# A change to a kernel

A Trainium2 kernel in Tile. Each change is traced through the code before it is run; then its result is given, and at the end why.

## The kernel

This version passes the check below. Parts that the changes do not touch are left out, as marked.

~~~python
from contextlib import ExitStack
import concourse.bass as bass
import concourse.tile as tile
from concourse import mybir
from concourse._compat import with_exitstack
from concourse.masks import make_identity
F32 = mybir.dt.float32
BF16 = mybir.dt.bfloat16
I32 = mybir.dt.int32
AF = mybir.ActivationFunctionType
ALU = mybir.AluOpType
AX = mybir.AxisListType
PSUM = bass.MemoryType.PSUM
P = 128
NEG = -1.0e30
MAGIC = 12582912.0
QMAX = 127.0
EPS = 1e-5
@with_exitstack
def decoder_layer(
    ctx: ExitStack,
    tc: tile.TileContext,
# ... lines 23 to 41 left out
):
    nc = tc.nc
    B, S, D = x.shape
    SK = ctx_in.shape[1]
    FF = w_gate.shape[0]
    NT = S // P
    NC = D // P
    H, HD, SL = 16, 16, 32
    NP = 2
    NS = 2
    NJ = 4
    NH = 2
    HT = NT // NH
    HS = S // NH
    NF = (FF + P - 1) // P
    FR = [min(P, FF - i * P) for i in range(NF)]
    QSCALE = 1.0 / HD**0.5
    const = ctx.enter_context(tc.tile_pool(name="const", bufs=1))
    xpool = ctx.enter_context(tc.tile_pool(name="xpool", bufs=1))
    fw = ctx.enter_context(tc.tile_pool(name="fw", bufs=1))
    small = ctx.enter_context(tc.tile_pool(name="small", bufs=3))
    xb = [xpool.tile([P, NT, D], F32, name=f"x{b}", tag=f"x{b}") for b in range(B)]
    def load_x(b, hf):
        nc.sync.dma_start(
            out=xb[b][:, hf * HT : (hf + 1) * HT, :],
            in_=x[b, hf * HS : (hf + 1) * HS, :].rearrange("(t p) d -> p t d", p=P),
        )
    w_pool = ctx.enter_context(tc.tile_pool(name="w_pool", bufs=1))
    w_s = w_pool.tile([P, NC, 3 * D], F32, name="w_s")
    wo_s = w_pool.tile([P, NC, D], F32, name="wo_s")
# ... lines 72 to 77 left out
        for hf in range(NH):
            load_x(b, hf)
    ident = const.tile([P, P], F32, name="ident")
    make_identity(nc, ident)
    ident_bf = const.tile([P, P], BF16, name="ident_bf")
    nc.vector.tensor_copy(ident_bf, ident)
    nokey = const.tile([P, 1], F32, name="nokey")
    neghalf = const.tile([P, NT], F32, name="neghalf")
    nc.gpsimd.memset(neghalf, -0.5)
    magic = const.tile([P, 1], F32, name="magic")
    nc.gpsimd.memset(magic, MAGIC)
    sig = []
    for i, clip in enumerate((clip_x, clip_down)):
        sg = const.tile([P, 1], F32, name=f"sig{i}")
# ... lines 92 to 96 left out
    mv3 = const.tile([P, B, NT, 2], F32, name="mv3")
    rs3 = const.tile([P, B, NT], F32, name="rs3")
    xmax = const.tile([P, B * NT], F32, name="xmax")
    wgT = fw.tile([P, NC, FF], BF16, name="wgT")
    wuT = fw.tile([P, NC, FF], BF16, name="wuT")
    wdT = fw.tile([P, NF, D], BF16, name="wdT")
    gsc = fw.tile([P, NF], F32, name="gsc")
    usc = fw.tile([P, NF], F32, name="usc")
    dsc = fw.tile([P, NC], F32, name="dsc")
    dsc_row = fw.tile([P, D], F32, name="dsc_row")
    nc.gpsimd.memset(gsc, 0.0)
    nc.gpsimd.memset(usc, 0.0)
    def rstd_of(mv, r):
        n = mv.shape[1]
        ve = small.tile([P, NT], F32, name="ve")[:, :n]
        nc.vector.tensor_scalar(ve, mv[:, :, 1], EPS, None, ALU.add)
        r0 = small.tile([P, NT], F32, name="r0")[:, :n]
        nc.gpsimd.tensor_tensor(r0, ve, neghalf[:, :n], ALU.pow)
        a = small.tile([P, NT], F32, name="nra")[:, :n]
        nc.vector.tensor_tensor(a, r0, r0, ALU.mult)
        c = small.tile([P, NT], F32, name="nrc")[:, :n]
        nc.vector.scalar_tensor_tensor(c, a, -0.5, ve, ALU.mult, ALU.mult)
        nc.vector.scalar_tensor_tensor(r, c, 1.5, r0, ALU.add, ALU.mult)
    def half_stats(b, hf, mv):
        st = small.tile([P, HT, 6], F32, name="bnst")
        for i in range(HT):
            t = hf * HT + i
            nc.vector.bn_stats(st[:, i, :], xb[b][:, t, :])
            nc.vector.bn_aggr(mv[:, t, :], st[:, i, :])
    with ExitStack() as att:
        att.enter_context(tc.manual_schedule(engines=None))
        wp = att.enter_context(tc.tile_pool(name="wp", bufs=1))
        stage = att.enter_context(tc.tile_pool(name="stage", bufs=2))
        work = att.enter_context(tc.tile_pool(name="work", bufs=2))
        ps_b = att.enter_context(tc.tile_pool(name="ps_b", bufs=8, space=PSUM))
        def bank(name):
            return ps_b.tile([P, 512], F32, name=name, tag="b")
        rows, qrows, onerow = [], [], []
        for o in range(NS):
            m = wp.tile([P, 1], F32, name=f"rows{o}")
            w = wp.tile([P, 1], F32, name=f"onerow{o}")
            for dst, first, n in ((m, o * HD, HD), (w, (1 - o) * HD, 1)):
                at = stage.tile([P, NJ, HD], F32, name="at", tag="stage")
                nc.gpsimd.memset(at, 0.0)
                nc.gpsimd.affine_select(
# ... lines 142 to 144 left out
                    fill=1.0,
                    base=-first,
                    pattern=[[-SL, NJ], [-1, n]],
                    channel_multiplier=1,
                )
                nc.vector.tensor_reduce(dst, at, AX.XY, ALU.max)
            q = wp.tile([P, 1], F32, name=f"qrows{o}")
            nc.vector.tensor_scalar(q, m, QSCALE, None, ALU.mult)
            rows.append(m)
            qrows.append(q)
            onerow.append(w)
        ones = wp.tile([1, P], F32, name="ones")
        nc.gpsimd.memset(ones, 1.0)
        f = stage.tile([P, 2, P], F32, name="cb_f", tag="stage")
# ... lines 159 to 168 left out
        cown = wp.tile([P, 2, P], BF16, name="cown")
        nc.vector.tensor_copy(cown, f)
        def slot_of(v, h):
            return v.rearrange("p h e -> p (h e)")[:, h * (HD + 1) : h * (HD + 1) + SL]
        vtiles = []
        for i in range(5):
            t = wp.tile([P, 2, H + 1, HD + 1], F32, name=f"vt{i}")
            nc.gpsimd.memset(t, 1.0)
            vtiles.append(t)
        turn = {"v": 0}
        def next_of(key, tiles):
            turn[key] += 1
            return tiles[(turn[key] - 1) % len(tiles)]
        wq_s, wk_s, wv_s = (w_s[:, :, i * D : (i + 1) * D] for i in range(3))
        wq_x = wp.tile([P, NC, D], F32, name="wq_x")
        wo_x = wp.tile([P, NC, D], F32, name="wo_x")
        kx = wp.tile([P, NP, NS, B * SK], F32, name="kx")
        vx = wp.tile([SK, B, H + 1, HD + 1], F32, name="vx")
        mb_n = wp.tile([P, NT, SK], BF16, name="mb_n")
        mb_t = wp.tile([SK, S], BF16, name="mb_t")
        bq_p = wp.tile([P, NP, NS], F32, name="bq_p")
        bk_p = wp.tile([P, NP, NS], F32, name="bk_p")
        bv_r = wp.tile([1, D], F32, name="bv_r")
        bo_b = wp.tile([P, D], F32, name="bo_b")
        def prep_cross():
            wx, cT, raws = {}, [], {}
            def load_biases():
                with nc.allow_non_contiguous_dma(reason="256-element biases"):
                    for name, src in (("q", bq), ("k", bk)):
                        raws[name] = small.tile([P, NP], F32, name="raw_b")
                        nc.sync.dma_start(out=raws[name], in_=src.rearrange("(g p) -> p g", p=P))
                nc.sync.dma_start(out=bv_r, in_=bv.rearrange("(o d) -> o d", o=1))
                nc.sync.dma_start(out=bo_b, in_=bo.partition_broadcast(P))
            def biases():
                for name, dst, by, plus in (("q", bq_p, qrows, None), ("k", bk_p, rows, onerow)):
                    for o in range(NS):
                        nc.vector.tensor_scalar(dst[:, :, o], raws[name], by[o], None, ALU.mult)
                        if plus is not None:
                            nc.vector.tensor_scalar(
                                dst[:, :, o], dst[:, :, o], plus[o], None, ALU.add
                            )
            def transposed(w, name, dst=None):
                def load():
                    raws[name] = stage.tile([P, NC, D], F32, name="raw_w", tag="stage")
                    nc.sync.dma_start(out=raws[name], in_=w.rearrange("(c p) i -> p c i", p=P))
                def turn():
                    wx[name] = dst
                    if dst is None:
                        wx[name] = work.tile([P, NC, D], F32, name=name, tag="wkv", bufs=1)
                    for ic in range(NC):
# ... lines 219 to 225 left out
                        nc.vector.tensor_copy(wx[name][:, ic, :], ps[:, 0:D])
                return [load, turn]
            def load_context():
                raws["c"] = stage.tile([SK, B, D], F32, name="craw", tag="stage")
                nc.sync.dma_start(out=raws["c"], in_=ctx_in.rearrange("b k d -> k b d"))
            def context():
                for c in range(NC):
                    t = work.tile([P, B, SK], F32, name="cT", tag="cT", bufs=2)
                    ps = bank("ps_c")
                    for b in range(B):
                        nc.tensor.transpose(
                            ps[:, b * SK : (b + 1) * SK],
                            raws["c"][:, b, c * P : (c + 1) * P],
                            ident[:SK, :SK],
                        )
                    nc.vector.tensor_copy(t.rearrange("p b k -> p (b k)"), ps[:, : B * SK])
                    cT.append(t)
            def keys():
                for g in range(NP):
# ... lines 245 to 262 left out
            def vals(b0, clear=False):
                if clear:
                    nc.gpsimd.memset(vx, 1.0)
                for b in range(b0, b0 + 2):
                    ps = bank("ps_vx")
                    for c in range(NC):
# ... lines 269 to 274 left out
                        )
                    nc.tensor.matmul(ps[:SK, :D], ones[:, :SK], bv_r, start=False, stop=True)
                    nc.vector.tensor_copy(
                        vx[:, b, 0:H, 0:HD], ps[:SK, :D].rearrange("p (h d) -> p h d", d=HD)
                    )
            def load_mask():
                raws["m"] = stage.tile([P, NT, SK], I32, name="mraw", tag="stage")
                nc.sync.dma_start(out=raws["m"], in_=mask.rearrange("(t p) k -> p t k", p=P))
            def mask_bias():
                nc.vector.tensor_scalar(mb_n, raws["m"], 0.0, NEG, ALU.is_equal, ALU.mult)
                best = small.tile([P, NT], F32, name="best")
                nc.vector.tensor_reduce(best, mb_n, AX.X, ALU.max)
                least = raws["l"] = small.tile([P, 1], F32, name="least")
                nc.vector.tensor_reduce(least, best, AX.X, ALU.min)
                nc.vector.tensor_scalar(least, least, -NEG, None, ALU.mult)
                nc.vector.tensor_tensor(least, least, least, ALU.subtract)
                raws["w"] = stage.tile([P, P], F32, name="allones", tag="stage")
                nc.gpsimd.memset(raws["w"], 1.0)
            def mask_T():
                ps = ps_b.tile([P, NT, P], BF16, name="ps_m", tag="b")
                for t in range(NT):
                    nc.tensor.transpose(ps[:SK, t, :], mb_n[:, t, :], ident_bf)
                nc.vector.tensor_copy(mb_t, ps[:SK].rearrange("p t q -> p (t q)"))
                ps = bank("ps_nk")
                nc.tensor.matmul(ps[:, 0:1], raws["w"], raws["l"], start=True, stop=True)
                nc.vector.tensor_copy(nokey, ps[:, 0:1])
            return [
                [load_biases, biases],
                transposed(Wk, "wk_x"),
                [load_context, context],
                [keys],
                transposed(Wv, "wv_x"),
                [lambda: vals(0, True), lambda: vals(2)],
                [load_mask, mask_bias, mask_T],
                transposed(Wq, "wq_x", wq_x),
                transposed(Wo, "wo_x", wo_x),
            ]
        def quantise_rows(raw, rows, scale_out, q):
            a = small.tile([P, 1], F32, name="wamax")
            nc.vector.tensor_reduce(a[:rows], raw, AX.X, ALU.max, apply_absolute_value=True)
            nc.vector.tensor_scalar(scale_out, a[:rows], 1.0 / QMAX, None, ALU.mult)
            inv = small.tile([P, 1], F32, name="winv")
            nc.vector.reciprocal(inv[:rows], scale_out)
            nc.vector.tensor_scalar(raw, raw, inv[:rows], MAGIC, ALU.mult, ALU.add)
            nc.vector.tensor_scalar(raw, raw, MAGIC + QMAX, MAGIC - QMAX - 1.0, ALU.min, ALU.max)
            nc.vector.tensor_scalar(q, raw, -MAGIC, None, ALU.add)
        def prep_ffn():
            def rows_of(w, dst, sc, f):
                n = FR[f]
                kept = {}
                def load():
                    kept["raw"] = stage.tile([P, D], F32, name="raw_f", tag="stage")
                    nc.sync.dma_start(out=kept["raw"][:n], in_=w[f * P : f * P + n, :])
                def quant():
                    kept["q"] = stage.tile([P, D], BF16, name="q_f", tag="stage_q")
                    quantise_rows(kept["raw"][:n], n, sc[:n, f : f + 1], kept["q"][:n])
                def turn():
                    ps = ps_b.tile([P, NC, P], BF16, name="ps_f", tag="b")
                    for c in range(NC):
                        nc.tensor.transpose(
                            ps[:, c, :n], kept["q"][:n, c * P : (c + 1) * P], ident_bf[:n, :n]
                        )
                    nc.vector.tensor_copy(dst[:, :, f * P : f * P + n], ps[:, :, :n])
                return [load, quant, turn]
            def down(c):
                kept = {}
                def load():
                    kept["raw"] = stage.tile([P, FF], F32, name="raw_d", tag="stage")
                    nc.sync.dma_start(out=kept["raw"], in_=w_down[c * P : (c + 1) * P, :])
                def quant():
                    kept["q"] = stage.tile([P, FF], BF16, name="q_d", tag="stage_q")
                    quantise_rows(kept["raw"], P, dsc[:, c : c + 1], kept["q"])
                    kept["w"] = stage.tile([P, P], F32, name="wide", tag="stage")
                    nc.vector.tensor_copy(kept["w"], dsc[:, c : c + 1].to_broadcast([P, P]))
                def turn():
                    ps = ps_b.tile([P, NF, P], BF16, name="ps_d", tag="b")
                    for f in range(NF):
                        n = FR[f]
                        nc.tensor.transpose(ps[:n, f, :], kept["q"][:, f * P : f * P + n], ident_bf)
                    full = FF // P
                    nc.vector.tensor_copy(
                        wdT[:, :full, c * P : (c + 1) * P], ps[:, :full, :]
                    )
                    if full < NF:
                        n = FR[-1]
                        nc.vector.tensor_copy(wdT[:n, full, c * P : (c + 1) * P], ps[:n, full, :])
                    ps = bank("ps_ds")
                    nc.tensor.transpose(ps[:, :P], kept["w"], ident)
                    nc.vector.tensor_copy(dsc_row[:, c * P : (c + 1) * P], ps[:, :P])
                return [load, quant, turn]
            pieces = []
            for w, dst, sc in ((w_gate, wgT, gsc), (w_up, wuT, usc)):
                for f in range(NF):
                    pieces.append(rows_of(w, dst, sc, f))
            return pieces + [down(c) for c in range(NC)]
        class Job:
            def __init__(self, kind, b):
                self.kind, self.b = kind, b
                self.xn, self.xnT, self.vs, self.q, self.k = {}, {}, {}, {}, {}
                self.aN, self.aT, self.mx, self.pts, self.av = {}, {}, {}, {}, {}
        def stats(job, hf):
            if hf == 0:
                job.mv = small.tile([P, NT, 2], F32, name="mv")
                job.rs = small.tile([P, NT], F32, name="rs")
            ts = slice(hf * HT, (hf + 1) * HT)
            half_stats(job.b, hf, job.mv)
            rstd_of(job.mv[:, ts, :], job.rs[:, ts])
        def normed(job, hf, tiles):
            eng = nc.vector if job is jobs[0] else nc.gpsimd
            for i in tiles:
                t = hf * HT + i
                xn = work.tile([P, D], F32, name="xn", tag="xn", bufs=4)
                job.xn[hf, i] = xn
                eng.tensor_scalar(
                    xn,
                    xb[job.b][:, t, :],
                    job.mv[:, t, 0:1],
                    job.rs[:, t : t + 1],
                    ALU.subtract,
                    ALU.mult,
                )
        def normed_T(job, hf):
            xnT = work.tile([P, NC, HS], F32, name="xnT", tag="xnT", bufs=4)
            for c in range(NC):
# ... lines 399 to 403 left out
                if c == 0:
                    nc.vector.tensor_copy(xnT[:, c, :], ps)
                else:
                    nc.scalar.copy(xnT[:, c, :], ps)
            job.xnT[hf] = xnT
        def add_bias(job, hf):
            xs = xb[job.b][:, hf * HT : (hf + 1) * HT, :]
            nc.gpsimd.tensor_tensor(
                xs, xs, bo_b.unsqueeze(1).to_broadcast([P, HT, D]), ALU.add
            )
        def values(job, t2):
            v = next_of("v", vtiles)
            ps = bank("ps_v")
            for i in range(2):
                t = t2 * 2 + i
                for c in range(NC):
                    nc.tensor.matmul(
# ... lines 421 to 426 left out
            nc.scalar.copy(v[:, :, 0:H, 0:HD], ps.rearrange("p (i h d) -> p i h d", i=2, d=HD))
            job.vs[t2] = v
        def project(job, g, which, hf):
            out = job.q if which == "q" else job.k
            w = wq_x if job.kind == "X" else (wq_s if which == "q" else wk_s)
            if hf == 0:
                for o in range(NS):
                    out[g, o] = work.tile([P, S], F32, name=which, tag="qk", bufs=8)
# ... lines 435 to 443 left out
            for o in range(NS):
                dst = out[g, o][:, hf * HS : (hf + 1) * HS]
                if job.kind == "X":
                    nc.scalar.activation(
                        dst, ps, AF.Identity, bias=bq_p[:, g, o : o + 1], scale=qrows[o]
                    )
                elif which == "q":
                    nc.scalar.activation(dst, ps, AF.Copy, scale=qrows[o])
                else:
                    nc.scalar.activation(dst, ps, AF.Identity, bias=onerow[o], scale=rows[o])
        def max_bias(job, g, o, u):
            if u == 0:
                job.mx[g, o] = work.tile([P, NJ, NT], F32, name="mx", tag="mx", bufs=3)
            job.nb = banks = [bank("sc_n") for _ in range(NJ)]
            for j in range(NJ):
                if job.kind == "S":
                    nc.tensor.matmul(
                        banks[j].rearrange("p (i a k) -> p i a k", i=2, a=2)[:, :, 1, :],
                        ident_bf,
                        cown,
                        start=True,
                        stop=True,
                        skip_group_check=True,
                    )
                else:
                    nc.tensor.matmul(
                        banks[j][:, : HT * SK],
                        ident_bf,
                        mb_n[:, u * HT : (u + 1) * HT, :].rearrange("p t k -> p (t k)"),
                        start=True,
                        stop=False,
                    )
        def maxima(job, g, o, u):
            q, mx, banks = job.q[g, o], job.mx[g, o], job.nb
            if job.kind == "S":
                k = job.k[g, o]
                for i in range(2):
                    t = 2 * u + i
                    k0 = max(t - 1, 0)
                    n = (t + 1 - k0) * P
                    for j in range(NJ):
                        r = slice(j * SL, (j + 1) * SL)
                        nc.tensor.matmul(
                            banks[j][:, (i + 1) * 2 * P - n : (i + 1) * 2 * P],
                            q[r, t * P : (t + 1) * P],
                            k[r, k0 * P : k0 * P + n],
                            start=False,
                            stop=True,
                            skip_group_check=True,
                        )
                tiles = 2
            else:
                k = kx[:, g, o, job.b * SK : (job.b + 1) * SK]
                banks = [t[:, : HT * SK] for t in banks]
                for i in range(HT):
                    t = u * HT + i
                    for j in range(NJ):
                        r = slice(j * SL, (j + 1) * SL)
                        nc.tensor.matmul(
                            banks[j][:, i * SK : (i + 1) * SK],
# ... lines 504 to 509 left out
            for j in range(NJ):
                if job.kind == "S" and u == 0:
                    parts = ((0, 1, banks[j][:, P : 2 * P]), (1, 2, banks[j][:, 2 * P :]))
                else:
                    parts = ((tiles * u, tiles * (u + 1), banks[j]),)
                for a, b, scores in parts:
                    nc.vector.tensor_reduce(
                        mx[:, j, a:b],
                        scores.rearrange("p (i k) -> p i k", i=b - a),
                        AX.X,
                        ALU.max,
                        negate=True,
                    )
        def put_maxima(job, g, o):
            ps = bank("ps_mx")
            nc.tensor.transpose(
                ps[: NJ * NT, :P], job.mx[g, o].rearrange("p j t -> p (j t)"), ident
            )
            mxT = work.tile([NJ * NT, P], F32, name="mxT", tag="mxT", bufs=2)
            nc.scalar.copy(mxT, ps[: NJ * NT, :P])
            for j in range(NJ):
                row = j * SL + (1 - o) * HD
                nc.sync.dma_start(
                    out=job.q[g, o][row : row + 1, :],
                    in_=mxT[j * NT : (j + 1) * NT, :],
                )
        def weight_bias(job, g, o, u):
            job.tb = banks = [bank("sc_t") for _ in range(NJ)]
            if job.kind == "X":
                s = slice(u * HS, (u + 1) * HS)
                for j in range(NJ):
                    nc.tensor.matmul(
                        banks[j][:SK], ident_bf[:SK, :SK], mb_t[:, s], start=True, stop=False
                    )
        def weights(job, g, o, u):
            q, banks = job.q[g, o], job.tb
            if job.kind == "S":
                k = job.k[g, o]
                w = 0
                for i in range(2):
                    t = 2 * u + i
                    n = min(2 * P, S - t * P)
                    for j in range(NJ):
                        r = slice(j * SL, (j + 1) * SL)
                        nc.tensor.matmul(
                            banks[j][:, w : w + n],
                            k[r, t * P : (t + 1) * P],
                            q[r, t * P : t * P + n],
                            start=True,
                            stop=True,
                        )
                    w += n
                for j in range(NJ):
                    pt = work.tile([P, 2, 2, P], F32, name="pt", tag="pt", bufs=16)
                    nc.scalar.activation(
                        pt.rearrange("p i a q -> p (i a q)")[:, :w], banks[j][:, :w], AF.Exp
                    )
                    nc.gpsimd.affine_select(
                        out=pt[:, :, 0, :],
                        in_=pt[:, :, 0, :],
                        compare_op=ALU.is_ge,
                        fill=0.0,
                        base=0,
                        pattern=[[0, 2], [1, P]],
                        channel_multiplier=-1,
                    )
                    job.pts[g, o, j, u] = pt
            else:
                k = kx[:, g, o, job.b * SK : (job.b + 1) * SK]
                s = slice(u * HS, (u + 1) * HS)
                for j in range(NJ):
                    r = slice(j * SL, (j + 1) * SL)
                    nc.tensor.matmul(banks[j][:SK], k[r, :], q[r, s], start=False, stop=True)
                for j in range(NJ):
                    pt = work.tile([SK, HS], F32, name="ptx", tag="pt", bufs=16)
                    nc.scalar.activation(pt, banks[j][:SK], AF.Exp)
                    job.pts[g, o, j, u] = pt
        def weighted_values(job, g, o, hf):
            ps = bank("ps_av")
            heads = [2 * NJ * g + 2 * j + o for j in range(NJ)]
            if job.kind == "S":
                t0 = hf * HT
                for kb in range(max(t0 - 1, 0), t0 + HT):
                    a0, a1 = max(kb, t0), min(kb + 2, t0 + HT)
                    for j in range(NJ):
                        nc.tensor.matmul(
                            ps[j * SL : (j + 1) * SL, (a0 - t0) * P : (a1 - t0) * P],
                            slot_of(job.vs[kb // 2][:, kb % 2], heads[j]),
                            job.pts[g, o, j, kb // 2][:, kb % 2, a0 - kb : a1 - kb, :],
                            start=(kb == max(t0 - 1, 0)),
                            stop=True,
                            skip_group_check=True,
                        )
            else:
                for j in range(NJ):
                    nc.tensor.matmul(
                        ps[j * SL : (j + 1) * SL, :],
                        slot_of(vx[:, job.b], heads[j]),
                        job.pts[g, o, j, hf],
                        start=True,
                        stop=True,
                    )
            job.av[g, o, hf] = work.tile([P, HS], F32, name="o_sb", tag="o_sb", bufs=1)
            nc.vector.transpose(job.av[g, o, hf], ps)
        def normalise(job, g, o, hf):
            if o == 0:
                job.aN[g, hf] = work.tile([P, HS], F32, name="aN", tag="aN", bufs=2)
            on = job.av[g, o, hf].rearrange("p (s e) -> p s e", e=SL)
            rec = small.tile([P, HS // SL, 1], F32, name="rec")
            nc.vector.reciprocal(rec, on[:, :, HD : HD + 1])
            aN = job.aN[g, hf].rearrange("p (s e) -> p s e", e=SL)
            nc.vector.tensor_tensor(
                aN[:, :, o * HD : (o + 1) * HD],
                on[:, :, 0:HD],
                rec.to_broadcast([P, HS // SL, HD]),
                ALU.mult,
            )
            if o == NS - 1:
                if g == 0:
                    job.aT[hf] = work.tile([P, NC, HS], F32, name="aT", tag="aT", bufs=3)
                nc.vector.transpose(job.aT[hf][:, g, :], job.aN[g, hf])
        def out_project(job, hf, t2):
            w = wo_x if job.kind == "X" else wo_s
            ps = bank("ps_op").rearrange("p (i d) -> p i d", i=2)
            for i in range(2):
                t = t2 * 2 + i
                for c in range(NC):
                    nc.tensor.matmul(
                        ps[:, i, :],
                        job.aT[hf][:, c, t * P : (t + 1) * P],
                        w[:, c, :],
                        start=(c == 0),
                        stop=(c == NC - 1),
                    )
            t0 = hf * HT + 2 * t2
            xs = xb[job.b][:, t0 : t0 + 2, :]
            nc.vector.tensor_tensor(xs, xs, ps, ALU.add)
        def third_norm(b, hf):
            ts = slice(hf * HT, (hf + 1) * HT)
            half_stats(b, hf, mv3[:, b, :, :])
            rstd_of(mv3[:, b, ts, :], rs3[:, b, ts])
            ends = small.tile([P, 2, HT], F32, name="ends")
            nc.vector.tensor_reduce(ends[:, 0, :], xb[b][:, ts, :], AX.X, ALU.max)
            nc.vector.tensor_reduce(ends[:, 1, :], xb[b][:, ts, :], AX.X, ALU.min)
            nc.vector.tensor_tensor(
                ends,
                ends,
                mv3[:, b, ts, 0].unsqueeze(1).to_broadcast([P, 2, HT]),
                ALU.subtract,
            )
            big = small.tile([P, HT], F32, name="big")
            nc.vector.scalar_tensor_tensor(
                big, ends[:, 1, :], -1.0, ends[:, 0, :], ALU.mult, ALU.max
            )
            nc.vector.tensor_tensor(
                xmax[:, b * NT + hf * HT : b * NT + (hf + 1) * HT], big, rs3[:, b, ts], ALU.mult
            )
        jobs = [Job(k, int(b)) for k, b in ("S0", "S1", "S2", "X0", "S3", "X1", "X2", "X3")]
        units, starts = [], {}
        for job in jobs:
            for g in range(NP):
                for o in range(NS):
                    starts[job, g, o] = len(units)
                    n = NT // 2 if job.kind == "S" else NH
                    units += [(job, g, o, u) for u in range(n)]
        LEAD = 5
        N = len(units)
        first, last = -LEAD - 2, N + 8
        tasks = []
        values_of, added, side, puts = {}, {}, {}, {}
        def task(a, by, cost, fn, *args):
            tasks.append((a, by, len(tasks), cost, fn, args))
        def beside(slot, fn, *args):
            side.setdefault(max(slot, first - 1), []).append((fn, args))
        def project_all(job, g, hf, a, by):
            for which in ("q", "k") if job.kind == "S" else ("q",):
                task(a, by, 1.0, project, job, g, which, hf)
        for job in jobs:
            S_ = job.kind == "S"
            t0 = starts[job, 0, 0]
            n0 = t0 - LEAD
            m = NT // 2 if S_ else NH
            for hf in range(NH):
                if job is jobs[0]:
                    at = first - 1
                    beside(at, stats, job, hf)
                    beside(at, normed, job, hf, range(HT))
                    task(first, first + hf, 0.6, normed_T, job, hf)
                    project_all(job, 0, hf, first, first + 1 + 2 * hf)
                elif S_:
                    at = n0 - 9 + 2 * hf
                    beside(at, stats, job, hf)
                    for i in range(0, HT, 2):
                        beside(at + 1 + i // 2, normed, job, hf, (i, i + 1))
                    task(at + 3, n0 - 3 + 2 * hf, 0.6, normed_T, job, hf)
                    project_all(job, 0, hf, at + 4, n0 - 1 + 2 * hf)
                else:
                    at = max(n0 - 7 + hf, added[job.b, hf] + 1)
                    beside(at, stats, job, hf)
                    beside(at + 1, normed, job, hf, range(HT))
                    beside(at + 1, add_bias, job, hf)
                    task(at + 2, n0 - 3 + hf, 0.6, normed_T, job, hf)
                    project_all(job, 0, hf, at + 2, n0 - 1 + hf)
                g = NP - 1
                n = starts[job, g, 0] - LEAD
                if S_:
                    project_all(job, g, hf, max(t0, first), n - 1 + 2 * hf)
                else:
                    project_all(job, g, hf, n - 4, n - 1 + hf)
            for g in range(NP):
                for o in range(NS):
                    tau = starts[job, g, o]
                    puts.setdefault(tau + m - LEAD, []).append((job, g, o))
                    for hf in range(NH):
                        at = tau + (hf + 1) * m // NH + 1
                        values_of.setdefault(at, []).append((job, g, o, hf))
            if S_:
                for t2 in range(NT // 2):
                    a, by = ((-3, -1), (-1, 1), (2, 4), (2, 4))[t2]
                    task(t0 + a, t0 + by, 1.0, values, job, t2)
            for hf in range(NH):
                end = tau + (hf + 1) * m // NH + 2
                for t2 in range(HT // 2):
                    task(end, end + 1 + 2 * t2, 1.0, out_project, job, hf, t2)
                added[job.b, hf] = end + 3
        x0 = starts[jobs[3], 0, 0] - LEAD
        for i, piece in enumerate(prep_cross()):
            at = 1 + 3 * i
            for j, fn in enumerate(piece):
                task(at + j, at + j, 0.3, fn)
        for i, (load, quant, put) in enumerate(prep_ffn()):
            at = x0 + 4 + 3 * i
            beside(at, load)
            beside(at + 1, quant)
            task(at + 3, at + 3, 0.2, put)
        for fn, args in side.pop(first - 1):
            fn(*args)
        for slot in range(first, last):
            now = units[slot] if 0 <= slot < N else None
            ahead = units[slot + LEAD] if 0 <= slot + LEAD < N else None
            for args in values_of.get(slot, ()):
                weighted_values(*args)
                normalise(*args)
            spent = 0.0
            cap = 1.15 if now and ahead else 2.3
            while True:
                ready = [t for t in tasks if t[0] <= slot]
                if not ready:
                    break
                t = min(ready, key=lambda t: (t[1], t[2]))
                if t[1] > slot and spent + t[3] > cap:
                    break
                tasks.remove(t)
                spent += t[3]
                t[4](*t[5])
                if t[4] is out_project:
                    job, hf, t2 = t[5]
                    if t2 == HT // 2 - 1:
                        assert slot < added[job.b, hf] + 1
                        if job.kind == "X":
                            beside(slot, third_norm, job.b, hf)
            for args in puts.get(slot, ()):
                put_maxima(*args)
            if ahead:
                max_bias(*ahead)
                if now and now[0].kind == "X":
                    weight_bias(*now)
                maxima(*ahead)
            if now:
                if not (ahead and now[0].kind == "X"):
                    weight_bias(*now)
                weights(*now)
            for fn, args in side.pop(slot, ()):
                fn(*args)
        assert not tasks and not side, (tasks, side)
    with ExitStack() as ffn:
        fp = ffn.enter_context(tc.tile_pool(name="fp", bufs=1))
        fwk = ffn.enter_context(tc.tile_pool(name="fwk", bufs=2))
        ps_f = ffn.enter_context(tc.tile_pool(name="ps_f", bufs=8, space=PSUM))
        warm = small.tile([P, 1], F32, name="warm")
        nc.scalar.activation(warm, sig[0], AF.Silu)
        def act_scale(maxima, sg, name):
            col = small.tile([P, 1], F32, name="gcol")
            nc.vector.tensor_reduce(col, maxima, AX.X, ALU.max)
            wide = fwk.tile([P, P], F32, name="gwide")
            nc.vector.tensor_copy(wide, col.to_broadcast([P, P]))
            ps = ps_f.tile([P, P], F32, name="ps_gm", tag="b")
            nc.tensor.transpose(ps, wide, ident)
            top = small.tile([P, 1], F32, name="gtop")
            nc.vector.tensor_reduce(top, ps, AX.X, ALU.max)
            scale = fp.tile([P, 1], F32, name=f"s_{name}")
            nc.vector.tensor_scalar(scale, top, sg, 1.0 / QMAX, ALU.mult, ALU.mult)
            inv = fp.tile([P, 1], F32, name=f"i_{name}")
            nc.vector.reciprocal(inv, scale)
            return scale, inv
        hT = fp.tile([P, NF, B * S], F32, name="hT")
        NB = B * S // HS
        hmax = fp.tile([P, NB + NF - 1], F32, name="hmax")
        nc.vector.memset(hmax, 0.0)
        sx, ix = act_scale(xmax, sig[0], "x")
        ax = fp.tile([P, B, NT], F32, name="ax")
        nc.vector.tensor_scalar(ax, rs3, ix, None, ALU.mult)
        cx = fp.tile([P, B, NT], F32, name="cx")
        nc.vector.scalar_tensor_tensor(cx, mv3[:, :, :, 0], -1.0, ax, ALU.mult, ALU.mult)
        def quantised_x(n):
            b, hf = divmod(n, NH)
            v = fwk.tile([P, HT, D], F32, name="v")
# ... lines 817 to 825 left out
            xq = fwk.tile([P, HT, D], BF16, name="xq")
            xqT = fwk.tile([P, NC, HS], BF16, name="xqT")
            ps = ps_f.tile([P, NC, HS], BF16, name="ps_x", tag="b")
            nc.vector.tensor_scalar(v, v, QMAX, -QMAX - 1.0, ALU.min, ALU.max)
            nc.vector.tensor_scalar(xq, v, MAGIC, -MAGIC, ALU.add, ALU.add)
            for i in range(HT):
# ... lines 832 to 835 left out
            nc.vector.tensor_copy(xqT, ps)
            return xqT
        def gate_up(n, xqT):
            s = slice(n * HS, (n + 1) * HS)
            if FR[-1] < P:
                nc.gpsimd.memset(hT[FR[-1] :, NF - 1, s], 0.0)
            for f in range(NF):
                r = FR[f]
                fs = slice(f * P, f * P + r)
                pg = ps_f.tile([P, HS], F32, name="pg", tag="b")
                pu = ps_f.tile([P, HS], F32, name="pu", tag="b")
# ... lines 847 to 851 left out
                act = fwk.tile([P, HS], F32, name="act", bufs=3)
# ... lines 853 to 856 left out
                if n == NB - 1:
                    nc.vector.tensor_reduce(
                        hmax[:r, n + f : n + f + 1],
                        hT[:r, f, s],
                        AX.X,
                        ALU.max,
                        apply_absolute_value=True,
                    )
            if n < NB - 1:
                nc.vector.tensor_reduce(
                    hmax[:, n : n + 1], hT[:, :, s], AX.XY, ALU.max, apply_absolute_value=True
                )
        xqT = quantised_x(0)
        nc.vector.tensor_scalar(gsc, gsc, sx, None, ALU.mult)
        nc.vector.tensor_scalar(usc, usc, sx, None, ALU.mult)
        for n in range(NB):
            after = quantised_x(n + 1) if n + 1 < NB else None
            gate_up(n, xqT)
            xqT = after
        sh, ih = act_scale(hmax, sig[1], "h")
        def quantised_h(q, t0, nt):
            t = hT[:, :, t0 * P : (t0 + nt) * P]
            nc.scalar.activation(t, t, AF.Identity, bias=magic, scale=ih)
            nc.vector.tensor_scalar(q, t, -MAGIC, QMAX, ALU.add, ALU.min)
            nc.vector.tensor_scalar(q, q, -QMAX - 1.0, None, ALU.max)
        def down(q, t0, nt):
            for t2 in range(nt // 2):
                po = ps_f.tile([P, 2, D], F32, name="po", tag="b")
                for i in range(2):
                    s = slice((t2 * 2 + i) * P, (t2 * 2 + i + 1) * P)
                    for f in range(NF):
                        r = FR[f]
# ... lines 889 to 894 left out
                        )
                b, t = divmod(t0 + 2 * t2, NT)
                y = fwk.tile([P, 2, D], F32, name="y", bufs=3)
                nc.vector.tensor_tensor(
                    y, po, dsc_row.unsqueeze(1).to_broadcast([P, 2, D]), ALU.mult
                )
                last = t0 + 2 * t2 + 2 == B * NT
                (nc.vector if last else nc.gpsimd).tensor_tensor(
                    y, y, xb[b][:, t : t + 2, :], ALU.add
                )
# ... lines 905 to 907 left out
        parts = [(0, 2), (2, 2)] + [(i * HT, HT) for i in range(1, NB)]
        ahead = []
        for i, (t0, nt) in enumerate(parts):
            q = fwk.tile([P, NF, nt * P], BF16, name="hq", tag=f"hq{nt}", bufs=2)
            quantised_h(q, t0, nt)
            if i == 0:
                nc.vector.tensor_scalar(dsc_row, dsc_row, sh, nokey, ALU.mult, ALU.add)
            ahead.append((q, t0, nt))
            if len(ahead) == 2:
                down(*ahead.pop(0))
        down(*ahead.pop(0))
_INS = [
    "x",
# ... lines 921 to 938 left out
_OUTS = [((4, 1024, 256), "float32")]
def kernel(**inputs):
# ... lines 941 to 945 left out
    nc = _bacc.Bacc("TRN2", target_bir_lowering=False, num_devices=1)
    arrays, args = {}, []
    for name in _INS:
        a = _np.ascontiguousarray(inputs[name])
        arrays[f"in_{name}_dram"] = a
        args.append(
            nc.dram_tensor(
                f"in_{name}_dram", a.shape, _mybir.dt.from_np(a.dtype), kind="ExternalInput"
            ).ap()
        )
    for i, (shape, dtype) in enumerate(_OUTS):
        dt = _mybir.dt.from_np(_np.dtype(dtype))
        args.append(nc.dram_tensor(f"out_{i}_dram", shape, dt, kind="ExternalOutput").ap())
    with _tile.TileContext(nc) as tc:
        decoder_layer(tc, *args)
    r = _run(nc, [arrays], core_ids=[0])
    return r.results[0]["out_0_dram"]
~~~

## The check

Each version is built for the chip and then run in the instruction-level simulator with its race detector on. The run must end, and the outputs must be finite and agree with the reference within bounds. A version can fail by a data race, a semaphore race, a deadlock, NaN or inf, wrong values, a read of memory that it has not written, or a refusal by the build. The simulator fills memory that was never written with NaN and refuses most reads of bytes that still belong to an earlier tile. Tile gives a tile its slot at its first write; tiles of one tag take their slots in the order in which the code first writes them, while other ready work may be reordered; a deadlock over slots is found when the kernel is built. The race detector takes semaphore waits and drains, with what follows from them, as order. Queue order serves between TensorE's matmuls and transposes, except in the row-tile case below; on another engine it does not order a compute instruction's write after an earlier compute instruction's read, whatever the distance. It also counts as data races, when nothing orders them, two engines on one PSUM bank and 32-partition quadrant, reads included; two matmuls from different row tiles of one tiling mode into one bank and quadrant; and two Pool instructions in which different Q7 cores both read or both write the same 16 partitions, the cores being counted from each operand's start partition. A wait on an engine's compute instruction covers its earlier compute instructions. Most reads of SBUF or PSUM bytes last written under another tensor's name are refused, padding included.

## Change 1, to the kernel above

~~~diff
--- before.py
+++ after.py
@@ -644,10 +644,12 @@
             t0 = hf * HT + 2 * t2
             xs = xb[job.b][:, t0 : t0 + 2, :]
             nc.vector.tensor_tensor(xs, xs, ps, ALU.add)
-        def third_norm(b, hf):
+        def third_stats(b, hf):
             ts = slice(hf * HT, (hf + 1) * HT)
             half_stats(b, hf, mv3[:, b, :, :])
             rstd_of(mv3[:, b, ts, :], rs3[:, b, ts])
+        def third_max(b, hf):
+            ts = slice(hf * HT, (hf + 1) * HT)
             ends = small.tile([P, 2, HT], F32, name="ends")
             nc.vector.tensor_reduce(ends[:, 0, :], xb[b][:, ts, :], AX.X, ALU.max)
             nc.vector.tensor_reduce(ends[:, 1, :], xb[b][:, ts, :], AX.X, ALU.min)
@@ -676,46 +678,59 @@
         N = len(units)
         first, last = -LEAD - 2, N + 8
         tasks = []
-        values_of, added, side, puts = {}, {}, {}, {}
+        beside = []
+        values_of, added, puts = {}, {}, {}
         def task(a, by, cost, fn, *args):
             tasks.append((a, by, len(tasks), cost, fn, args))
-        def beside(slot, fn, *args):
-            side.setdefault(max(slot, first - 1), []).append((fn, args))
-        def project_all(job, g, hf, a, by):
-            for which in ("q", "k") if job.kind == "S" else ("q",):
+        def aside(a, by, cost, fn, *args):
+            beside.append((a, by, len(beside), cost, fn, args))
+        def next_in(queue, slot, spent, cap):
+            ready = [t for t in queue if t[0] <= slot]
+            if not ready:
+                return None
+            t = min(ready, key=lambda t: t[1:3])
+            if t[1] > slot and spent and spent + t[3] > cap:
+                return None
+            queue.remove(t)
+            return t
+        def project_all(job, g, hf, *when):
+            for which, (a, by) in zip(("q", "k") if job.kind == "S" else ("q",), when):
                 task(a, by, 1.0, project, job, g, which, hf)
-        for job in jobs:
+        for j, job in enumerate(jobs):
             S_ = job.kind == "S"
             t0 = starts[job, 0, 0]
             n0 = t0 - LEAD
             m = NT // 2 if S_ else NH
             for hf in range(NH):
-                if job is jobs[0]:
-                    at = first - 1
-                    beside(at, stats, job, hf)
-                    beside(at, normed, job, hf, range(HT))
+                if j == 0:
+                    stats(job, hf)
+                    normed(job, hf, range(HT))
                     task(first, first + hf, 0.6, normed_T, job, hf)
-                    project_all(job, 0, hf, first, first + 1 + 2 * hf)
+                    by = first + 1 + 2 * hf
+                    project_all(job, 0, hf, (first, by), (first, by))
                 elif S_:
                     at = n0 - 9 + 2 * hf
-                    beside(at, stats, job, hf)
+                    aside(at - 4, at, 2.1, stats, job, hf)
                     for i in range(0, HT, 2):
-                        beside(at + 1 + i // 2, normed, job, hf, (i, i + 1))
-                    task(at + 3, n0 - 3 + 2 * hf, 0.6, normed_T, job, hf)
-                    project_all(job, 0, hf, at + 4, n0 - 1 + 2 * hf)
+                        aside(at + 1 + i // 2, at + 1 + i // 2, 0.0, normed, job, hf, (i, i + 1))
+                    task(at + 3, at + 3, 0.6, normed_T, job, hf)
+                    by = n0 - 2 + 2 * hf
+                    project_all(job, 0, hf, (at + 4, by), (at + 4, by + 1))
                 else:
-                    at = max(n0 - 7 + hf, added[job.b, hf] + 1)
-                    beside(at, stats, job, hf)
-                    beside(at + 1, normed, job, hf, range(HT))
-                    beside(at + 1, add_bias, job, hf)
-                    task(at + 2, n0 - 3 + hf, 0.6, normed_T, job, hf)
-                    project_all(job, 0, hf, at + 2, n0 - 1 + hf)
+                    there = added[job.b, hf] + 1
+                    at = max(n0 - 8 + 2 * hf, there)
+                    aside(max(at - 4, there), at, 2.1, stats, job, hf)
+                    aside(at + 1, at + 1, 0.0, normed, job, hf, range(HT))
+                    aside(at + 1, at + 1, 0.0, add_bias, job, hf)
+                    task(at + 2, at + 2, 0.6, normed_T, job, hf)
+                    project_all(job, 0, hf, (at + 2, n0 - 1 + hf))
                 g = NP - 1
                 n = starts[job, g, 0] - LEAD
                 if S_:
-                    project_all(job, g, hf, max(t0, first), n - 1 + 2 * hf)
+                    a = t0 if j else first
+                    project_all(job, g, hf, (a, t0 + 2 * hf), (a, t0 + 2 * hf + 1))
                 else:
-                    project_all(job, g, hf, n - 4, n - 1 + hf)
+                    project_all(job, g, hf, (n - 4, n - 1 + hf))
             for g in range(NP):
                 for o in range(NS):
                     tau = starts[job, g, o]
@@ -725,25 +740,32 @@
                         values_of.setdefault(at, []).append((job, g, o, hf))
             if S_:
                 for t2 in range(NT // 2):
-                    a, by = ((-3, -1), (-1, 1), (2, 4), (2, 4))[t2]
+                    a, by = ((-3, -1), (-1, 1), (3, 3), (4, 4))[t2]
                     task(t0 + a, t0 + by, 1.0, values, job, t2)
+            then = jobs[j + 1].kind if j + 1 < len(jobs) else ""
             for hf in range(NH):
                 end = tau + (hf + 1) * m // NH + 2
                 for t2 in range(HT // 2):
-                    task(end, end + 1 + 2 * t2, 1.0, out_project, job, hf, t2)
-                added[job.b, hf] = end + 3
+                    if S_ and then == "S":
+                        by = end + 5 + 2 * t2 + hf
+                    elif S_ and job.b < B - 1:
+                        by = end + 2 + 2 * t2
+                    elif then == "S":
+                        by = end + 4 + t2 + hf
+                    else:
+                        by = end + t2 + (then == "X")
+                    task(end, by, 1.0, out_project, job, hf, t2)
+                added[job.b, hf] = by
         x0 = starts[jobs[3], 0, 0] - LEAD
         for i, piece in enumerate(prep_cross()):
-            at = 1 + 3 * i
-            for j, fn in enumerate(piece):
-                task(at + j, at + j, 0.3, fn)
+            at = 5 + 3 * i
+            for k, fn in enumerate(piece):
+                task(at + k, at + k, 0.3, fn)
         for i, (load, quant, put) in enumerate(prep_ffn()):
-            at = x0 + 4 + 3 * i
-            beside(at, load)
-            beside(at + 1, quant)
-            task(at + 3, at + 3, 0.2, put)
-        for fn, args in side.pop(first - 1):
-            fn(*args)
+            at = x0 - 1 + 3 * i
+            aside(at, at, 0.0, load)
+            aside(at + 1, at + 2, 2.1, quant)
+            task(at + 4, at + 5, 0.2, put)
         for slot in range(first, last):
             now = units[slot] if 0 <= slot < N else None
             ahead = units[slot + LEAD] if 0 <= slot + LEAD < N else None
@@ -751,23 +773,17 @@
                 weighted_values(*args)
                 normalise(*args)
             spent = 0.0
-            cap = 1.15 if now and ahead else 2.3
-            while True:
-                ready = [t for t in tasks if t[0] <= slot]
-                if not ready:
-                    break
-                t = min(ready, key=lambda t: (t[1], t[2]))
-                if t[1] > slot and spent + t[3] > cap:
-                    break
-                tasks.remove(t)
+            cap = 1.35 if now and ahead else 2.3
+            while t := next_in(tasks, slot, spent, cap):
                 spent += t[3]
-                t[4](*t[5])
-                if t[4] is out_project:
-                    job, hf, t2 = t[5]
-                    if t2 == HT // 2 - 1:
-                        assert slot < added[job.b, hf] + 1
-                        if job.kind == "X":
-                            beside(slot, third_norm, job.b, hf)
+                fn, args = t[4:]
+                fn(*args)
+                if fn is out_project:
+                    job, hf, t2 = args
+                    if t2 == HT // 2 - 1 and job.kind == "X":
+                        late = slot if slot >= N else slot + 4
+                        aside(slot, late, 2.1, third_stats, job.b, hf)
+                        aside(slot, late, 2.6, third_max, job.b, hf)
             for args in puts.get(slot, ()):
                 put_maxima(*args)
             if ahead:
@@ -779,9 +795,11 @@
                 if not (ahead and now[0].kind == "X"):
                     weight_bias(*now)
                 weights(*now)
-            for fn, args in side.pop(slot, ()):
-                fn(*args)
-        assert not tasks and not side, (tasks, side)
+            spent = 0.0
+            while t := next_in(beside, slot, spent, 1.5):
+                spent += t[3]
+                t[4](*t[5])
+        assert not tasks and not beside, (tasks, beside)
     with ExitStack() as ffn:
         fp = ffn.enter_context(tc.tile_pool(name="fp", bufs=1))
         fwk = ffn.enter_context(tc.tile_pool(name="fwk", bufs=2))
~~~

### Trace

1. Hunks in diff order.
   - `third_norm` splits into `third_stats` (mv3, rs3; small tags bnst, ve, r0, nra, nrc) and `third_max` (ends, big, xmax).
   - `beside` becomes a list, with `aside` and `next_in` as helpers. `project_all` takes one window per q or k.
   - S0's `stats` and `normed` are emitted directly. All windows of `stats`, `normed`, `normed_T`, `project` and `add_bias` move (tags xn, xnT, qk, mv, rs).
   - Windows of `values` and `out_project` move (vt tiles, aT, xb), and so does `added`.
   - `prep_cross` starts at 5. The `prep_ffn` windows move (tags stage, stage_q).
   - The loop takes cap 1.35 and a second loop of cap 1.5. The two third functions are queued dynamically.

2. Numbers. S is 1024, so NT=8, HT=4, HS=512. An S job has 16 units and an X job 8. The starts are S0 0, S1 16, S2 32, X0 48, S3 56, X1 72, X2 80, X3 88. N=96, first=-7, last=104.

3. Queue mechanics. Each tuple is (a, by, index, cost, fn, args). `t[4:]` unpacks to two values, and `t[1:3]` is (by, index). A non-empty tuple is true. `if t[1] > slot and spent and ...` never refuses work that is due, so everything runs by max(a, by). Inner loops of the job loop use hf, g, o, t2 and i, so the new outer `j` is not overwritten before `jobs[j + 1]`.

4. Does the direct emission for S0 change the order? The old `side.pop(first - 1)` held stats h0, normed h0, stats h1, normed h1 only, because S1's old earliest slot was 2. The sequence is the same. The eight xn tiles on four buffers need only the h0 transposes on TensorE, whose inputs come earlier.

5. Can an xn tile be rewritten before its transpose in the code? For S1, `at` is 2 and 4. Normed pairs for h0 come at 3 and 4, and `normed_T` is forced at 5 in the task phase. h1's pair comes at 5 in the later side phase. For X3, `at` is 75 and 77: normed 76, transpose 77, normed 78, transpose 79. Equal a and by pin these slots, which settles it.

6. xb before an X norm. The deadlines of the last `out_project` per half are S0 23/26, S1 39/42, S2 52/54, S3 74/76. X stats may start at 31/33 (b=0), 55/57 (b=1), 63/65 (b=2) and 75/77 (b=3). The tightest is X3: the add is due at 74 and stats come at 75. `max(at - 4, there)` closes it. Within a slot `add_bias` follows `normed` by index, and X's own projections out start later.

7. Projection against use. S1's q/k h0 are due at 9/10 and the first maxima come at slot 11. h1 is due at 11/12, is read from unit 2 at slot 13, and `put_maxima` comes at 15. S1 group 1 is due at 16/17 and 18/19, with maxima at 19 and 21. For X0, h0 is due at 42 and h1 at 43; maxima come at 43 and 44, and the put at 45. S0's are due at -6 and -4, with maxima at -5 and -3. Tasks precede maxima within a slot, so each read has its write.

8. The qk tag has 8 buffers, and an S job fills all of them. Could S1's k tiles be written before S0's g0,o1 pair is last read (slot 7)?
   - Slot 6: `biases` 0.3, then q h0 gives 1.3, under 1.35. It takes the pair free since slot 3. k h0 would give 2.3 and stops.
   - Slot 7: `normed_T` 0.6, and k would give 1.6, so it stops.
   - Slot 8: load 0.3 plus k h0 1.0 fits. The slot 7 weights are already in the code.

9. The other transitions of that tag.
   - S2: slots 21 to 24 are filled by out_project, normed_T, mask work and values. q h0 lands at 25 and k h0 at 26, after slot 23, the last read of S1's g0,o1.
   - S3: slot 44 takes X0 g1 h0 and 46 takes h1. Slot 47 has `normed_T`. q h0 lands at 48 and k h0 at 50; S2's g1,o1 ends at 47.
   - S3's g1 starts at 56, after X0's last weights at 55. X1, X2 and X3 need two tiles at a time, and they are free by 59, 63, 67, 71, 75 and 79.

10. xnT has 4 buffers. S2 h0 is written at 21, and S0's last readers are at 4. X0 h0 is at 37, with S1 values finished at 20. S3 h0 is at 45, S2 finished at 36. X1 at 61 follows X0's g1 projections due at 47. X2 at 69 follows S3's at 60, and X3 at 77 and 79 follows X1's at 71.

11. aT has 3 buffers, and the output windows moved later. First writes come at S1 h1 25 (needs S0 h0, due 23), S2 h0 39 (S0 h1, 26), S2 h1 41 (S1 h0, 39), X0 h0 52 (S1 h1, 42), X0 h1 53 (S2 h0, 52), S3 h0 63 (S2 h1, 54) and S3 h1 65 (X0 h0, 62). Then X1 76/77 needs 64 and 74, X2 84/85 needs 76 and 83, X3 92/93 needs 84 and 91. The narrowest gap is slot 53 against 52, and it holds because due tasks always run.

12. Values. `weighted_values` for h1 first runs at t0+5, and vs[3] is due at t0+4. For the vt reuse, S1's second tile cannot be written before slot 15, after that slot's `weighted_values` call. Its third goes to vt1 at 19, last read at 17.

13. `prep_cross` now ends at 30, and X0's first use of wq_x and bq_p is at 42. kx, mb_n, mb_t and vx are emitted by 25 for reads from slot 43. Stage holds at most mraw with allones.

14. `prep_ffn`: load at L=42+3i, quant by L+2, put L+4 to L+5. The next load is at L+3, after the quant. stage_q holds two q tiles, and the third comes no earlier than L+7. For the down pieces, could wide0, raw1 and wide1 need three stage buffers? `quantise_rows` reads raw1 for the last time before wide1 is written, so two suffice.
   FF is not printed, but ps_d as one PSUM bank bounds NF at 8. That is 18 pieces and a last put by 98, inside last=104.

15. Third functions. Is an index from `len(beside)` safe when items are removed? The two asides are appended back to back with the same `late`, so stats has the lower index and runs before max. Half h's t2=0 add has an earlier deadline than t2=1. For slots from 96 on, `late = slot` forces them before the loop ends, and X3's are due by 99. The final assert therefore sees empty lists, and xmax, mv3 and rs3 are full before the FFN.

16. New neighbours on VectorE and GpSimd are the same instruction kinds. Side work takes no PSUM bank, and the bank order inside a slot is kept. The left-out lines of `project`, `values` and `normed_T` are not altered.

17. Weighing. No fault was found. The riskiest new access is the aT first write for X0 h1 at slot 53 with S2 h0's last reader due at 52, closed by `by = end + 2 + 2 * t2`. Next is the qk allocation at slot 8. What remains is slot pressure inside the builder that the count by program slot may miss. The forecast is a pass.

Verdict before the run: it passes the check (chance of passing: 88 in 100).

### Result

The version passed the check. It also gave the right result on a Trainium2 chip.

## Why change 1 passed

A near version deadlocked:

~~~text
DeadlockException: Deadlock detected!
Tile xn_3265 (needed by I-3266, InstTensorScalarPtr from kernel.py::388) is waiting for a slot of tag 'xn' (without tag= or offset=, a tile's tag is its name) of pool 'work' (bufs=4); all of that tag's slots are held by xn_3206, xn_3208, xn_3210, xn_3212.
Tile sc_t_3359 (needed by I-3363, InstMatmult from kernel.py::554) is waiting for a slot of tag 'b' of pool 'ps_b' (bufs=8); all of that tag's slots are held by ps_av_3294, ps_op_3318, sc_n_3333, sc_n_3334, sc_n_3335, sc_n_3336, sc_t_3357, sc_t_3358.
If the tiles on a line above must be live at the same time, raise bufs= for their tag or give some of them another tag.
[cut]
~~~

From that version to this one (the hunks that bear on the fault; 5 others are left out):

~~~diff
--- before.py
+++ after.py
@@ -714,14 +714,14 @@
                     for i in range(0, HT, 2):
                         aside(at + 1 + i // 2, at + 1 + i // 2, 0.0, normed, job, hf, (i, i + 1))
-                    task(at + 3, n0 - 4 + 2 * hf, 0.6, normed_T, job, hf)
+                    task(at + 3, at + 3, 0.6, normed_T, job, hf)
                     by = n0 - 2 + 2 * hf
                     project_all(job, 0, hf, (at + 4, by), (at + 4, by + 1))
                 else:
                     there = added[job.b, hf] + 1
-                    at = max(n0 - 7 + hf, there)
+                    at = max(n0 - 8 + 2 * hf, there)
                     aside(max(at - 4, there), at, 2.1, stats, job, hf)
                     aside(at + 1, at + 1, 0.0, normed, job, hf, range(HT))
                     aside(at + 1, at + 1, 0.0, add_bias, job, hf)
-                    task(at + 2, n0 - 3 + hf, 0.6, normed_T, job, hf)
+                    task(at + 2, at + 2, 0.6, normed_T, job, hf)
                     project_all(job, 0, hf, (at + 2, n0 - 1 + hf))
                 g = NP - 1
~~~

`xn` has `bufs=4`, one half of an X job or two pairs of an S job. The place that could most easily break is the fifth `xn` write: if it stands in the code before `normed_T` has read the first four, GpSimd waits for a slot that only later TensorE code frees, while GpSimd work queued behind it is held. The rule comes from the message and the check's slot rule.

The passing lines are `task(at + 3, at + 3, 0.6, normed_T, job, hf)` for S and, for X, `task(at + 2, at + 2, 0.6, normed_T, job, hf)` with `at = max(n0 - 8 + 2 * hf, there)`. For X0, `normed` runs at 36, the transpose at 37, the next `normed` at 38.

The near version let the transpose drift to `n0 - 3 + hf` and spaced halves one slot apart: X0 `normed` at 37 and 38, transpose anywhere from 38 to 40. Its S window had the same slack, from `at + 3` to `n0 - 4 + 2 * hf`. The message shows `xn_3265` waiting on four held tiles, with `sc_t_3359` waiting for a bank. The holders' adjacent ids, 3206 to 3212, suggest an X job's `range(HT)`; which job is not printed, so this is likely.

The trace in hindsight. The forecast was right. Step 5 decided it: "Equal a and by pin these slots", and its slots for S1 and X3 recount correctly. Step 3's reading of `next_in`, that due work is never refused, is what makes the pin hold. Two statements are false. Step 1 says that all windows of `stats`, `normed`, `normed_T`, `project` and `add_bias` move; the `normed` slots of S1 to S3, S0's `normed_T` and first-group `project` windows and the X jobs' second-group `project` windows are unchanged. Step 11: "the output windows moved later". The last deadline was `end + 3`; it is now later for S0, S1, S2 and X0, but earlier for S3, X1 and X2 (`end + 2`) and for X3 (`end + 1`). The aT slots listed there still recount. Step 17 ranked aT first, and the near version broke at xn. Its doubt about slot pressure is settled by the pass. Step 14 bounded the unprinted FF through `ps_d`.

To carry over. When a manually scheduled kernel gets flexible task windows, check for each tag that the reader, at its latest, stands in the code before the earliest write that needs its buffer; here that is `normed_T` against the next half's `normed` on the four `xn` slots. In an S job both fall in one slot, which is enough because the task loop runs before the side loop. The order is the safe one, not a necessary one: S0 writes all eight `xn` tiles, on VectorE, before its first `normed_T` and passes.
